# A change to a kernel

A Trainium2 kernel in Tile for eight cores. Each change is traced through the code before it is run; then its result is given, and at the end why.

## The inputs

From the reference program:

~~~python
kernel_name = 'mk_decoder_postln_d1_seqx_r4_f38077'
~~~

The reference program's inputs, by name, type and shape, before any split over the cores:

~~~text
x: bfloat16 [1, 2048, 256]
ctx_768: bfloat16 [1, 1601, 192]
L0_attn_Wr: bfloat16 [1024, 256]
L0_attn_br: bfloat16 [1024]
L0_attn_Wk: bfloat16 [1024, 256]
L0_attn_bk: bfloat16 [1024]
L0_attn_Wv: bfloat16 [1024, 256]
L0_attn_bv: bfloat16 [1024]
L0_attn_Wo: bfloat16 [256, 1024]
L0_attn_bo: bfloat16 [256]
L0_attn_time_decay: bfloat16 [1024]
L0_attn_U: bfloat16 [1024]
L0_xattn_ln1_g: bfloat16 [256]
L0_xattn_ln1_b: bfloat16 [256]
L0_xattn_ln2_g: bfloat16 [192]
L0_xattn_ln2_b: bfloat16 [192]
L0_xattn_Wq: bfloat16 [256, 256]
L0_xattn_bq: bfloat16 [256]
L0_xattn_Wk: bfloat16 [192, 256]
L0_xattn_bk: bfloat16 [256]
L0_xattn_Wv: bfloat16 [192, 256]
L0_xattn_bv: bfloat16 [256]
L0_xattn_Wo: bfloat16 [256, 256]
L0_xattn_bo: bfloat16 [256]
L0_ffn_w1: bfloat16 [1024, 256]
L0_ffn_conv_w: bfloat16 [1024, 1, 3]
L0_ffn_conv_b: bfloat16 [1024]
L0_ffn_w2: bfloat16 [256, 1024]
~~~

## The kernel

This version passes the check below.

~~~python
import math
import concourse.tile as tile
from concourse import bass, mybir
from concourse.masks import make_identity
AF = mybir.ActivationFunctionType
ALU = mybir.AluOpType
AX = mybir.AxisListType
F32 = mybir.dt.float32
BF = mybir.dt.bfloat16
F16 = mybir.dt.float16
CORES = ("core_a", "core_b", "hbm")
EPS = 1e-5
_E = math.exp(-1.0 / 12.0)
EPS_R = _E / 2.0
EPS_K = _E + 0.3 * 1.0 / 11.0
EPS_V = _E
E_LO = math.exp(-20.0)
E_HI = math.exp(10.0)
RND = 1536.0
def input_shard_spec():
    return {
        "L0_ffn_w1": (CORES, None),
        "L0_ffn_conv_w": (CORES, None, None),
        "L0_ffn_w2": (None, CORES),
    }
def kernel(tc, ins, outs):
    nc = tc.nc
    G = [list(range(8))]
    v, a, g, pe, sp = nc.vector, nc.scalar, nc.gpsimd, nc.tensor, nc.sync
    x_in = ins["x"][0]
    ctx = ins["ctx_768"][0]
    S = 1601
    ET = mybir.EngineType
    with tc.sbuf_pool(name="sb", bufs=1) as sb, tc.psum_pool(name="ps", bufs=8) as psp, tc.manual_schedule(
        engines={ET.PE, ET.DVE, ET.Activation, ET.SP, ET.Pool}
    ):
        def st(shape, dt, name):
            return sb.tile(shape, dt, name=name)
        def bank(shape, dt=F32):
            return psp.tile(shape, dt, name="b", tag="b")
        why = "pid < 8, and the factor (pid < 6) keeps the rows inside the context"
        pid_a = a.partition_id()
        x_nat = st([128, 2, 256], BF, "x_nat")
        x_ext = st([86, 3, 256], BF, "x_ext")
        xs = (pid_a > 0) * (pid_a * 256 - 1 - (pid_a > 6))
        xs = nc.s_assert_within(xs, 0, 2048 - 258, skip_runtime_bounds_check_because="pid < 8")
        a.dma_start(out=x_ext[:], in_=x_in[bass.ds(xs, 258), :].rearrange("(i p) c -> p i c", p=86))
        rows = st([64, 1024], BF, "rows")
        brr = st([128, 1024], BF, "brr")
        v.memset(rows[:], 0.0)
        ones = st([128, 512], BF, "ones")
        v.memset(ones[:], 1.0)
        v.memset(brr[:], 0.0)
        row = lambda n: ins[n][:].unsqueeze(0)
        a.preload_act_table_set("exp_and_others")
        a.dma_start(out=x_nat[:], in_=x_in[bass.ds(pid_a * 256, 256), :].rearrange("(i p) c -> p i c", p=128))
        wkT = st([128, 2, 1024], BF, "wkT")
        wvT = st([128, 2, 1024], BF, "wvT")
        wrT = st([128, 2, 1024], BF, "wrT")
        woT = st([128, 8, 256], BF, "woT")
        wq = st([128, 2, 256], BF, "wq")
        wqT = st([128, 2, 256], BF, "wqT")
        wkxT = st([128, 2, 256], BF, "wkxT")
        wvxT = st([128, 2, 192], BF, "wvxT")
        wvx = st([128, 2, 256], BF, "wvx")
        wox = st([128, 2, 256], BF, "wox")
        sp.dma_start(out=rows[0:64:32, :], in_=row("L0_attn_bk").to_broadcast([2, 1024]))
        sp.dma_start_transpose(out=wkT[:], in_=ins["L0_attn_Wk"][:, :])
        sp.dma_start_transpose(out=wvT[:], in_=ins["L0_attn_Wv"][:, :])
        sp.dma_start_transpose(out=wrT[:], in_=ins["L0_attn_Wr"][:, :])
        sp.dma_start_transpose(out=woT[:], in_=ins["L0_attn_Wo"][:, :])
        wkx = st([96, 2, 256], BF, "wkx")
        sp.dma_start(out=wq[:], in_=ins["L0_xattn_Wq"][:, :].rearrange("(c p) n -> p c n", p=128))
        sp.dma_start(out=wkx[:], in_=ins["L0_xattn_Wk"][:, :].rearrange("(c p) n -> p c n", p=96))
        sp.dma_start(out=wvx[:, 0, :], in_=ins["L0_xattn_Wv"][0:128, :])
        sp.dma_start(out=wvx[0:64, 1, :], in_=ins["L0_xattn_Wv"][128:192, :])
        sp.dma_start(out=wox[:], in_=ins["L0_xattn_Wo"][:, :].rearrange("(c p) n -> p c n", p=128))
        idb = st([128, 128], BF, "idb")
        make_identity(nc, idb[:])
        ioi = st([64, 256], mybir.dt.int32, "ioi")
        g.iota(ioi[:], pattern=[[1, 256]], base=-255, channel_multiplier=0)
        iop = st([64, 1], mybir.dt.int32, "iop")
        g.iota(iop[:], pattern=[[1, 1]], base=0, channel_multiplier=1)
        g.dma_start(out=rows[2:64:32, :], in_=row("L0_attn_time_decay").to_broadcast([2, 1024]))
        g.dma_start(out=rows[3:64:32, :], in_=row("L0_attn_time_decay").to_broadcast([2, 1024]))
        g.dma_start(out=rows[4:64:32, :], in_=row("L0_attn_bv").to_broadcast([2, 1024]))
        g.dma_start(out=rows[1:64:32, :], in_=row("L0_attn_U").to_broadcast([2, 1024]))
        pid_g = g.partition_id()
        c_nat = st([128, 2, 192], BF, "c_nat")
        def crows(full, last):
            val = (pid_g < 6) * (pid_g * 256 + (full - last)) + last
            return nc.s_assert_within(val, 0, last, skip_runtime_bounds_check_because=why)
        vecB = st([12, 128], BF, "vecB")
        col = lambda n, lo, k: ins[n][lo : lo + k * 128].rearrange("(r c) -> r c", c=128)
        g.dma_start(out=c_nat[0:65, 0, :], in_=ctx[bass.ds(crows(0, 1536), 65), :])
        g.dma_start(out=c_nat[65:128, 0, :], in_=ctx[bass.ds(crows(65, 1538), 63), :])
        g.dma_start(out=c_nat[:, 1, :], in_=ctx[bass.ds(crows(128, 1473), 128), :])
        w1s = st([128, 256], BF, "w1s")
        w2s = st([128, 2, 128], BF, "w2s")
        cws = st([128, 3], BF, "cws")
        g.dma_start(out=w1s[:], in_=ins["L0_ffn_w1"][:, :])
        g.dma_start(out=w2s[:], in_=ins["L0_ffn_w2"][:, :].rearrange("(c p) h -> p c h", p=128))
        g.dma_start(out=brr[0:1, :], in_=row("L0_attn_br"))
        g.dma_start(out=cws[:], in_=ins["L0_ffn_conv_w"][:, :, :].rearrange("h o k -> h (o k)"))
        dup = lambda n: ins[n][128:192].unsqueeze(0).to_broadcast([2, 64])
        g.dma_start(out=vecB[0:2, :], in_=col("L0_xattn_ln1_g", 0, 2))
        g.dma_start(out=vecB[2:4, :], in_=col("L0_xattn_ln1_b", 0, 2))
        g.dma_start(out=vecB[4:6, :], in_=col("L0_xattn_bq", 0, 2))
        g.dma_start(out=vecB[6:8, :], in_=col("L0_xattn_bv", 0, 2))
        sp.dma_start(out=vecB[8:9, :], in_=col("L0_xattn_ln2_g", 0, 1))
        sp.dma_start(out=vecB[9:10, :].rearrange("o (r c) -> o r c", r=2), in_=dup("L0_xattn_ln2_g").unsqueeze(0))
        sp.dma_start(out=vecB[10:11, :], in_=col("L0_xattn_ln2_b", 0, 1))
        sp.dma_start(out=vecB[11:12, :].rearrange("o (r c) -> o r c", r=2), in_=dup("L0_xattn_ln2_b").unsqueeze(0))
        brow = st([1, 1536], BF, "brow")
        sp.dma_start(out=brow[:, 0:256], in_=row("L0_attn_bo"))
        sp.dma_start(out=brow[:, 256:512], in_=row("L0_xattn_bo"))
        sp.dma_start(out=brow[:, 512:1536], in_=row("L0_ffn_conv_b"))
        scratch = bank([128, 512])
        def spin(n, w=376):
            for _ in range(n):
                pe.matmul(scratch[:, 72 : 72 + w], lhsT=ones[:, 0:128], rhs=ones[:, 0:w], start=True, stop=True)
        spin(7)
        idh = st([128, 128], F16, "idh")
        v.tensor_copy(idh[:], idb[:])
        ones32 = st([128, 128], F32, "ones32")
        v.memset(ones32[:], 1.0)
        neghalf = st([128, 2], F32, "neghalf")
        v.memset(neghalf[:], -0.5)
        pid_v = v.partition_id()
        tab = st([128, 16], F32, "tab")
        v.memset(tab[:, 0:8], 1.0)
        v.memset(tab[:, 8:16], 0.0)
        wvo = st([128, 2, 256], BF, "wvo")
        bvo = st([128, 256], BF, "bvo")
        v.memset(wvo[64:128, 1, :], 0.0)
        v.memset(bvo[:], 0.0)
        vp = st([128, 2, 257], BF, "vp")
        v.memset(vp[:, :, 256:257], 1.0)
        hp = st([128, 10, 4], BF, "hp")
        v.memset(hp[:], 0.0)
        mask = st([128, 8], F32, "mask")
        v.tensor_copy(mask[:], tab[:, bass.ds(8 - pid_v, 8)])
        kc = st([64, 1], F32, "kc")
        k8 = st([64, 8], F32, "k8")
        v.tensor_scalar(iop[:], iop[:], 31, None, op0=ALU.bitwise_and)
        v.tensor_reduce(k8[:, 5:6], mask[0:64, :], axis=AX.X, op=ALU.add)
        v.tensor_copy(kc[:], iop[:])
        v.tensor_scalar(k8[:, 5:6], k8[:, 5:6], 256.0, -1792.0, op0=ALU.mult, op1=ALU.add)
        v.tensor_scalar(k8[:, 0:1], kc[:], 2.0, None, op0=ALU.is_lt)
        v.tensor_scalar(k8[:, 1:2], kc[:], 1.0, -1.0, op0=ALU.is_equal, op1=ALU.mult)
        v.tensor_scalar(k8[:, 2:3], kc[:], 2.0, k8[:, 5:6], op0=ALU.is_equal, op1=ALU.mult)
        v.tensor_scalar(k8[:, 3:4], kc[:], 3.0, None, op0=ALU.is_equal)
        lk = st([64, 128], BF, "lk")
        lw = st([64, 256], BF, "lw")
        lv = st([64, 128], BF, "lv")
        v.tensor_scalar(k8[:, 7:8], kc[:], 4.0, None, op0=ALU.is_equal)
        v.tensor_tensor(k8[:, 6:7], k8[:, 0:1], k8[:, 7:8], op=ALU.add)
        v.tensor_scalar(k8[:, 6:7], k8[:, 6:7], -3.0e38, None, op0=ALU.mult)
        v.tensor_tensor(k8[:, 4:5], k8[:, 1:2], k8[:, 2:3], op=ALU.add)
        v.tensor_scalar(lk[:], ones[0:64, 0:128], k8[:, 0:1], None, op0=ALU.mult)
        v.tensor_scalar(lv[:], ones[0:64, 0:128], k8[:, 7:8], None, op0=ALU.mult)
        xT = st([128, 2, 260], BF, "xT")
        v.memset(xT[:, :, 0:260:259], 0.0)
        xo = nc.s_assert_within(pid_v * 0 + 1 + (pid_v > 6) - (pid_v < 1), 0, 2, skip_runtime_bounds_check_because="pid < 8")
        pxt = bank([128, 2, 512], BF)
        for c in range(2):
            for i in range(3):
                pe.transpose(pxt[:, c, i * 86 : (i + 1) * 86], x_ext[:, i, c * 128 : (c + 1) * 128], idb[0:86, 0:86])
        spin(4)
        v.tensor_copy(xT[:, :, 1:259], pxt[:, :, 0:258])
        xd = st([128, 2, 256], BF, "xd")
        xk = st([128, 2, 256], BF, "xk")
        xv = st([128, 2, 256], BF, "xv")
        xr = st([128, 2, 256], BF, "xr")
        def interp(o, e, lo, hi):
            v.scalar_tensor_tensor(o[:, :, lo:hi], xd[:, :, lo:hi], float(e), xT[:, :, bass.ds(xo + (2 + lo), hi - lo)], op0=ALU.mult, op1=ALU.add)
        v.tensor_tensor(xd[:], xT[:, :, bass.ds(xo, 256)], xT[:, :, bass.ds(xo + 2, 256)], op=ALU.subtract)
        interp(xk, EPS_K, 0, 128)
        v.tensor_scalar(rows[:], rows[:], k8[:, 6:7], None, op0=ALU.max)
        interp(xk, EPS_K, 128, 256)
        interp(xv, EPS_V, 0, 128)
        v.tensor_scalar(lw[:], ioi[:], k8[:, 3:4], k8[:, 4:5], op0=ALU.mult, op1=ALU.add)
        interp(xv, EPS_V, 128, 256)
        eu = st([128, 2, 1024], BF, "eu")
        ee = st([128, 2, 1024], BF, "ee")
        vv = st([128, 2, 1024], BF, "vv")
        ev = st([128, 2, 1024], BF, "ev")
        euv = st([128, 2, 1024], BF, "euv")
        bsl = [slice(0, 512), slice(512, 1024)]
        tsl = [slice(0, 128), slice(128, 256)]
        zk, zv = {}, {}
        def k_mm(i):
            for b in range(2):
                zk[i, b] = bank([128, 512])
                for c in range(2):
                    pe.matmul(zk[i, b][:], lhsT=xk[:, c, tsl[i]], rhs=wkT[:, c, bsl[b]], start=(c == 0), stop=False)
            for b in range(2):
                r = slice(32 * b, 32 * b + 5)
                pe.matmul(zk[i, b][:], lhsT=lk[r, :], rhs=rows[r, bsl[b]], start=False, stop=True)
        def w_mm(i):
            for b in range(2):
                r = slice(32 * b, 32 * b + 5)
                pe.matmul(zk[i, b][:], lhsT=lw[r, tsl[i]], rhs=rows[r, bsl[b]], start=False, stop=True, skip_group_check=True)
        def v_mm(i):
            for b in range(2):
                zv[i, b] = bank([128, 512])
                for c in range(2):
                    pe.matmul(zv[i, b][:], lhsT=xv[:, c, tsl[i]], rhs=wvT[:, c, bsl[b]], start=(c == 0), stop=False)
            for b in range(2):
                r = slice(32 * b, 32 * b + 5)
                pe.matmul(zv[i, b][:], lhsT=lv[r, :], rhs=rows[r, bsl[b]], start=False, stop=True)
        def clip(t, i):
            v.tensor_scalar(t[:, i, :], t[:, i, :], E_HI, E_LO, op0=ALU.min, op1=ALU.max)
        cst = st([128, 2, 6], F32, "cst")
        cmv = st([128, 2, 2], F32, "cmv")
        cve = st([128, 2], F32, "cve")
        crs = st([128, 2], F32, "crs")
        tots = st([128, 18], F32, "tots")
        k_mm(0)
        for b in range(2):
            a.activation(eu[:, 0, bsl[b]], zk[0, b][:], AF.Exp)
        k_mm(1)
        for b in range(2):
            a.activation(eu[:, 1, bsl[b]], zk[1, b][:], AF.Exp)
        v_mm(0)
        for i in range(2):
            v.bn_stats(cst[:, i, :], c_nat[:, i, :])
        for i in range(2):
            v.bn_aggr(cmv[:, i, :], cst[:, i, :])
        clip(eu, 0)
        v.tensor_scalar(cve[:], cmv[:, :, 1], EPS, None, op0=ALU.add)
        g.tensor_tensor(crs[:], cve[:], neghalf[:], op=ALU.pow)
        tri = st([128, 256], BF, "tri")
        g.memset(tri[:], 1.0)
        g.affine_select(
            out=tri[:], in_=tri[:], pattern=[[1, 256]], compare_op=ALU.is_gt, fill=0.0, base=0, channel_multiplier=-1
        )
        w_mm(0)
        w_mm(1)
        a.copy(vv[:, 0, bsl[0]], zv[0, 0][:])
        v_mm(1)
        for i in range(2):
            for b in range(2):
                a.activation(ee[:, i, bsl[b]], zk[i, b][:], AF.Exp)
        a.copy(vv[:, 1, bsl[0]], zv[1, 0][:])
        interp(xr, EPS_R, 0, 256)
        clip(eu, 1)
        v.tensor_copy(vv[:, 0, bsl[1]], zv[0, 1][:])
        xc = st([128, 2, 256], BF, "xc")
        for i in range(2):
            v.tensor_scalar(xc[:, i, 0:192], c_nat[:, i, :], cmv[:, i, 0:1], crs[:, i : i + 1], op0=ALU.subtract, op1=ALU.mult)
        v.tensor_copy(xc[:, :, 192:256], xc[:, :, 128:192])
        v.tensor_reduce(tots[:, 16:17], w1s[:], axis=AX.X, op=ALU.add, apply_absolute_value=True)
        v.tensor_reduce(tots[:, 17:18], w2s[:].rearrange("p c h -> p (c h)"), axis=AX.X, op=ALU.add, apply_absolute_value=True)
        g.tensor_tensor(euv[:, 0, :], eu[:, 0, :], vv[:, 0, :], op=ALU.mult)
        clip(ee, 0)
        v.tensor_tensor(ev[:, 0, :], ee[:, 0, :], vv[:, 0, :], op=ALU.mult)
        v.tensor_copy(vv[:, 1, bsl[1]], zv[1, 1][:])
        clip(ee, 1)
        v.tensor_tensor(ev[:, 1, :], ee[:, 1, :], vv[:, 1, :], op=ALU.mult)
        sig = st([128, 8, 256], BF, "sig")
        ptot = scratch[:, 464:480]
        def totals(q, src):
            for j in range(8):
                for i in range(2):
                    pe.matmul(
                        ptot[:, q * 8 + j : q * 8 + j + 1], lhsT=src[:, i, j * 128 : (j + 1) * 128], rhs=ones[:, 0:1],
                        start=(i == 0), stop=(i == 1),
                    )
        for j in range(0, 8, 2):
            if j == 6:
                totals(1, ee)
                totals(0, ev)
            z = bank([128, 2, 256])
            for h in range(2):
                js = slice((j + h) * 128, (j + h + 1) * 128)
                for c in range(2):
                    pe.matmul(z[:, h, :], lhsT=wrT[:, c, js], rhs=xr[:, c, :], start=(c == 0), stop=False)
                pe.matmul(z[:, h, :], lhsT=brr[:, js], rhs=ones[:, 0:256], start=False, stop=True)
            a.activation(sig[:, j : j + 2, :], z[:], AF.Tanh, scale=0.5)
        tot_all = st([128, 8, 18], F32, "tot_all")
        ctxT_all = st([128, 8, 512], BF, "ctxT_all")
        vp_all = st([128, 8, 514], BF, "vp_all")
        w1_all = st([128, 8, 768], BF, "w1_all")
        w2_all = st([128, 8, 256], BF, "w2_all")
        hl_all = st([128, 8, 4], BF, "hl_all")
        fin_all = [st([128, 8, 256], BF, "fin_all%d" % i) for i in range(2)]
        v.tensor_copy(tots[:, 0:16], ptot)
        pct = bank([128, 2, 256], BF)
        for i in range(2):
            for c in range(2):
                pe.transpose(pct[:, c, i * 128 : (i + 1) * 128], xc[:, i, c * 128 : (c + 1) * 128], idb[:])
        a.preload_act_table_set("natural_log_exp_and_others")
        with tc.collective(
            replica_groups=G,
            shared_outs=[tot_all[:], ctxT_all[:], vp_all[:], w1_all[:], w2_all[:], hl_all[:], fin_all[0][:], fin_all[1][:]],
            sems=8,
        ) as cc:
            def allgather(dst, src, k):
                inc = cc.remote_dma_broadcast_einops(dst[:], src, remote_sem=cc.sems[k], repeat="R p f -> S p R f")
                cc.wait_inc(cc.sems[k], inc, acquire=[dst[:]])
            allgather(tot_all, tots[:], 0)
            ab = []
            def ab_mm(j):
                js = slice(j * 128, (j + 1) * 128)
                t = bank([128, 2, 256])
                ab.append(t)
                for q, s1, s2 in ((1, ee, eu), (0, ev, euv)):
                    pe.matmul(t[:, q, :], lhsT=s1[:, 0, js], rhs=tri[:], start=True, stop=False)
                    pe.matmul(t[:, q, 128:256], lhsT=s1[:, 1, js], rhs=tri[:, 0:128], start=False, stop=False)
                    pe.matmul(t[:, q, 0:128], lhsT=s2[:, 0, js], rhs=idb[:], start=False, stop=False)
                    pe.matmul(t[:, q, 128:256], lhsT=s2[:, 1, js], rhs=idb[:], start=False, stop=True)
            cols = st([128, 12], F32, "cols")
            colb = st([128, 12], BF, "colb")
            ctxT = st([128, 2, 256], BF, "ctxT")
            tv = st([128, 4], BF, "tv")
            mw = st([128, 2, 256], BF, "mw")
            g2s = st([128, 2], F32, "g2s")
            us = st([128, 2], F32, "us")
            tmp = st([128, 16, 8], F32, "tmp")
            base = st([128, 16], F32, "base")
            wsum = st([128, 2], F32, "wsum")
            G1, B1, BQ, BV, G2, B2 = 0, 2, 4, 6, 8, 10
            v.tensor_tensor(euv[:, 1, :], eu[:, 1, :], vv[:, 1, :], op=ALU.mult)
            v.tensor_copy(ctxT[:], pct[:])
            allgather(ctxT_all, ctxT[:].rearrange("p c k -> p (c k)"), 1)
            ab_mm(0)
            ab_mm(1)
            for j in range(2, 8):
                ab_mm(j)
            v.tensor_tensor(
                tmp[:], tot_all[:, :, 0:16].rearrange("p r f -> p f r"), mask[:].unsqueeze(1).to_broadcast([128, 16, 8]), op=ALU.mult
            )
            v.tensor_reduce(base[:], tmp[:], axis=AX.X, op=ALU.add)
            v.tensor_reduce(wsum[:], tot_all[:, :, 16:18].rearrange("p r f -> p f r"), axis=AX.X, op=ALU.add)
            v.tensor_scalar(
                sig[:].rearrange("p j t -> p (j t)"), sig[:].rearrange("p j t -> p (j t)"), 0.5, 0.5, op0=ALU.mult, op1=ALU.add
            )
            lnB = st([128, 8, 256], F32, "lnB")
            rB = st([128, 8, 256], BF, "rB")
            rs = st([128, 8, 256], BF, "rs")
            P = st([128, 8, 256], BF, "P")
            def wo_mm(j):
                for i in range(2):
                    pe.matmul(
                        po[:, i, :], lhsT=P[:, j, tsl[i]], rhs=woT[:, j, :], start=False, stop=(j == 7), skip_group_check=True
                    )
            def ln_b(h):
                a.activation(lnB[:, h, :], ab[h][:, 1, :], AF.Ln, bias=base[:, 8 + h : 9 + h], scale=1.0)
            def exp_b(j):
                a.activation(rB[:, j : j + 2, :], lnB[:, j : j + 2, :], AF.Exp, scale=-1.0)
            def p_calc(j):
                v.tensor_tensor(rs[:, j : j + 2, :], rB[:, j : j + 2, :], sig[:, j : j + 2, :], op=ALU.mult)
                for h in (j, j + 1):
                    v.scalar_tensor_tensor(P[:, h, :], ab[h][:, 0, :], base[:, h : h + 1], rs[:, h, :], op0=ALU.add, op1=ALU.mult)
            pt = scratch[:, 452:456]
            pu = scratch[:, 456:458]
            pws = scratch[:, 450:452]
            wm = st([128, 2], F32, "wm")
            wi = st([128, 2], F32, "wi")
            pcb = scratch[:, 488:500].bitcast(BF)[:, 0:12]
            pe.transpose(pcb, vecB[:], idb[0:12, 0:12])
            po = bank([128, 2, 256])
            for i in range(2):
                pe.matmul(po[:, i, :], lhsT=ones[0:1, 0:128], rhs=brow[:, 0:256], start=(i == 0), stop=False, skip_group_check=True)
            for h in range(8):
                ln_b(h)
                if h > 0 and h % 2 == 0:
                    exp_b(h - 2)
                    p_calc(h - 2)
            exp_b(6)
            wo_mm(0)
            wo_mm(1)
            pwv = bank([128, 2, 192], BF)
            for e in range(2):
                es_ = slice(e * 128, (e + 1) * 128)
                for c in range(2):
                    pe.transpose(pwv[:, e, c * 128 : c * 128 + (128, 64)[c]], wvx[0 : (128, 64)[c], c, es_], idb[0 : (128, 64)[c], 0 : (128, 64)[c]])
            wo_mm(2)
            wo_mm(3)
            v.tensor_copy(cols[:], pcb)
            v.tensor_copy(colb[:], pcb)
            pwk = bank([128, 2, 192], BF)
            pwq = bank([128, 2, 256], BF)
            for e in range(2):
                es_ = slice(e * 128, (e + 1) * 128)
                for c in range(2):
                    pe.transpose(pwk[:, e, c * 96 : (c + 1) * 96], wkx[:, c, es_], idb[0:96, 0:96])
            wo_mm(4)
            wo_mm(5)
            for e in range(2):
                es_ = slice(e * 128, (e + 1) * 128)
                for c in range(2):
                    pe.transpose(pwq[:, e, c * 128 : (c + 1) * 128], wq[:, c, es_], idb[:])
            for e in range(2):
                for c in range(2):
                    pe.matmul(pt[:, e : e + 1], lhsT=wq[:, c, e * 128 : (e + 1) * 128], rhs=colb[:, B1 + c : B1 + c + 1], start=(c == 0), stop=(c == 1))
                pe.matmul(pt[:, 2 + e : 3 + e], lhsT=wvx[:, 0, e * 128 : (e + 1) * 128], rhs=colb[:, B2 : B2 + 1], start=True, stop=False)
                pe.matmul(pt[:, 2 + e : 3 + e], lhsT=wvx[0:64, 1, e * 128 : (e + 1) * 128], rhs=colb[0:64, B2 + 1 : B2 + 2], start=False, stop=True)
            pe.matmul(pws, lhsT=ones32[:], rhs=wsum[:], start=True, stop=True)
            a.copy(wvxT[:], pwv[:])
            a.copy(wkxT[:, :, 0:192], pwk[:])
            a.copy(wkxT[:, :, 192:256], pwk[:, :, 128:192])
            a.copy(wqT[:], pwq[:])
            p_calc(6)
            v.tensor_tensor(tv[:], pt, cols[:, BQ : BQ + 4], op=ALU.add)
            v.tensor_scalar(wm[:], pws, 1.0 / 262144.0, 1e-5, op0=ALU.mult, op1=ALU.max)
            v.reciprocal(wi[:], wm[:])
            v.tensor_scalar(g2s[:], cols[:, G2 : G2 + 2], 1.0 / 16.0, None, op0=ALU.mult)
            wo_mm(6)
            wo_mm(7)
            for c in range(2):
                for e in range(2):
                    pe.matmul(pu[:, c : c + 1], lhsT=wkxT[:, e, c * 128 : (c + 1) * 128], rhs=tv[:, e : e + 1], start=(e == 0), stop=(e == 1))
            pm = bank([128, 2, 256])
            for c in range(2):
                for e in range(2):
                    pe.matmul(pm[:, c, :], lhsT=wqT[:, e, c * 128 : (c + 1) * 128], rhs=wkxT[:, e, :], start=(e == 0), stop=(e == 1))
            pw = bank([128, 2, 256])
            for e in range(2):
                pe.matmul(pw[:, 0, :], lhsT=wvxT[:, e, 0:128], rhs=wox[:, e, :], start=(e == 0), stop=(e == 1))
            for e in range(2):
                pe.matmul(pw[0:64, 1, :], lhsT=wvxT[:, e, 128:192], rhs=wox[:, e, :], start=(e == 0), stop=(e == 1))
            pbv = bank([1, 256])
            for e in range(2):
                pe.matmul(pbv[:], lhsT=tv[:, 2 + e : 3 + e], rhs=wox[:, e, :], start=(e == 0), stop=False)
            pe.matmul(pbv[:], lhsT=ones[0:1, 0:1], rhs=brow[:, 256:512], start=False, stop=True)
            for c in range(2):
                a.activation(mw[:, c, :], pm[:, c, :], AF.Identity, scale=cols[:, G1 + c : G1 + c + 1])
            a.activation(wvo[:, 0, :], pw[:, 0, :], AF.Identity, scale=cols[:, G2 : G2 + 1])
            a.activation(wvo[0:64, 1, :], pw[0:64, 1, :], AF.Identity, scale=cols[0:64, G2 + 1 : G2 + 2])
            a.copy(bvo[0:1, :], pbv[:])
            def vp_mm(i):
                pe.matmul(pvp[:, i, :], lhsT=ctxT[:, 0, tsl[i]], rhs=wvo[:, 0, :], start=True, stop=False)
                pe.matmul(pvp[:, i, :], lhsT=ctxT[:, 1, tsl[i]], rhs=wvo[:, 1, :], start=False, stop=False)
                pe.matmul(pvp[:, i, :], lhsT=ones[:, 0:128], rhs=bvo[:], start=False, stop=True)
            def stats(r, name):
                s6 = st([128, 6], F32, name + "s6")
                mv = st([128, 2], F32, name + "mv")
                v.bn_stats(s6[:], r)
                v.bn_aggr(mv[:], s6[:])
                return mv
            wir = st([1, 128], BF, "wir")
            x1 = st([128, 2, 256], F32, "x1")
            x1hT = [st([128, 2, 128], BF, "x1hT%d" % i) for i in range(2)]
            r1 = [st([128, 256], F32, "r1_%d" % i) for i in range(2)]
            mv1, rst1x, rst1 = [], [], []
            x1h = [st([128, 256], BF, "x1h_%d" % i) for i in range(2)]
            qT = [[st([128, 128], BF, "qT%d%d" % (i, c)) for c in range(2)] for i in range(2)]
            q1 = st([128, 256], F16, "q1")
            cwf = st([128, 3], F32, "cwf")
            q1t = st([128, 3, 256], BF, "q1t")
            vv2 = [st([128, 2], F32, "vv2_%d" % i) for i in range(2)]
            for i in range(2):
                rst1x.append(st([128, 1], F32, "rst1x%d" % i))
                rst1.append(st([128, 1], F32, "rst1%d" % i))
                v.tensor_tensor(r1[i][:], po[:, i, :], x_nat[:, i, :], op=ALU.add)
                mv1.append(stats(r1[i][:], "l1_%d" % i))
                v.tensor_scalar(vv2[i][:, 1:2], mv1[i][:, 1:2], 1.0 + EPS, EPS * EPS, op0=ALU.mult, op1=ALU.add)
                g.tensor_tensor(rst1x[i][:], vv2[i][:, 1:2], neghalf[:, 0:1], op=ALU.pow)
            v.tensor_tensor(us[:], pu, g2s[:], op=ALU.mult)
            v.tensor_scalar(q1[:], w1s[:], wi[:, 0:1], RND, op0=ALU.mult, op1=ALU.add)
            v.tensor_scalar(x1h[0][:], r1[0][:], mv1[0][:, 0:1], rst1x[0][:], op0=ALU.subtract, op1=ALU.mult)
            v.tensor_scalar(q1[:], q1[:], RND - 1.0, RND + 1.0, op0=ALU.max, op1=ALU.min)
            v.tensor_copy(cwf[:], cws[:])
            v.tensor_scalar(wir[:], ones[0:1, 0:128], wi[0:1, 0:1], None, op0=ALU.mult)
            v.tensor_scalar(x1h[1][:], r1[1][:], mv1[1][:, 0:1], rst1x[1][:], op0=ALU.subtract, op1=ALU.mult)
            px1, pq = {}, {}
            def x1_t(i):
                px1[i] = bank([128, 2, 128], BF)
                for c in range(2):
                    pe.transpose(px1[i][:, c, :], x1h[i][:, c * 128 : (c + 1) * 128], idb[:])
                a.copy(x1hT[i][:], px1[i][:])
            def q_mm(i):
                for c2 in range(2):
                    pq[i, c2] = bank([128, 128])
                    for c in range(2):
                        pe.matmul(pq[i, c2][:], lhsT=mw[:, c, c2 * 128 : (c2 + 1) * 128], rhs=x1hT[i][:, c, :], start=(c == 0), stop=(c == 1))
                v.tensor_scalar(qT[i][0][:], pq[i, 0][:], g2s[:, 0:1], us[:, 0:1], op0=ALU.mult, op1=ALU.add)
                a.activation(qT[i][1][:], pq[i, 1][:], AF.Identity, scale=g2s[:, 1:2], bias=us[:, 1:2])
            spin(4)
            x1_t(0)
            pvp = bank([128, 2, 256])
            vp_mm(0)
            q_mm(0)
            vp_mm(1)
            x1_t(1)
            q_mm(1)
            a.copy(vp[:, :, 0:256], pvp[:])
            allgather(vp_all, vp[:].rearrange("p i n -> p (i n)"), 2)
            for k in range(3):
                v.tensor_scalar(q1t[:, k, :], q1[:], RND, cwf[:, k : k + 1], op0=ALU.subtract, op1=ALU.mult)
            pq1 = bank([128, 6, 128], BF)
            for k in range(3):
                for c in range(2):
                    pe.transpose(pq1[:, k * 2 + c, :], q1t[:, k, c * 128 : (c + 1) * 128], idb[:])
            w1t = st([128, 768], BF, "w1t")
            a.copy(w1t[:], pq1[:].rearrange("p k h -> p (k h)"))
            allgather(w1_all, w1t[:], 3)
            for i in range(2):
                v.tensor_scalar(vv2[i][:, 0:1], mv1[i][:, 1:2], EPS, None, op0=ALU.add)
                g.tensor_tensor(rst1[i][:], vv2[i][:, 0:1], neghalf[:, 0:1], op=ALU.pow)
            for i in range(2):
                g.tensor_scalar(x1[:, i, :], r1[i][:], mv1[i][:, 0:1], rst1[i][:], op0=ALU.subtract, op1=ALU.mult)
            q2 = st([128, 2, 128], F16, "q2")
            q2b = st([128, 2, 128], BF, "q2b")
            g.tensor_scalar(q2[:], w2s[:], wi[:, 1:2], RND, op0=ALU.mult, op1=ALU.add)
            g.tensor_scalar(q2[:], q2[:], RND - 1.0, RND + 1.0, op0=ALU.max, op1=ALU.min)
            g.tensor_scalar(q2b[:], q2[:], RND, None, op0=ALU.subtract)
            NCH = [512, 512, 512, S - 1536]
            NK = 13
            pT = st([128, NK, 256], BF, "pT")
            es = [st([128, 1664], BF, "es%d" % i) for i in range(2)]
            mx4 = [st([128, 4], F32, "mx4_%d" % i) for i in range(2)]
            nm = [st([128, 1], F32, "nm_%d" % i) for i in range(2)]
            tail = bank([128, 512])
            scs = [[None] * 4, [None] * 4]
            def score(i):
                def c0(n):
                    w = NCH[n]
                    if n < 3:
                        scs[i][n] = bank([128, 512])[:]
                        pe.matmul(
                            scs[i][n].rearrange("p (s k) -> p s k", s=2), lhsT=qT[i][0][:],
                            rhs=ctxT_all[:, 2 * n : 2 * n + 2, 0:256], start=True, stop=False,
                        )
                    else:
                        scs[i][n] = (tail if i == 0 else scratch)[:, 0:w]
                        pe.matmul(scs[i][n], lhsT=qT[i][0][:], rhs=ctxT_all[:, 6, 0:w], start=True, stop=False)
                def c1(n):
                    w = NCH[n]
                    h = slice(64 * (n % 2), 64 * (n % 2) + 64)
                    if n < 3:
                        pe.matmul(
                            scs[i][n].rearrange("p (s k) -> p s k", s=2), lhsT=qT[i][1][h, :],
                            rhs=ctxT_all[h, 2 * n : 2 * n + 2, 256:512], start=False, stop=True,
                        )
                    else:
                        pe.matmul(scs[i][n], lhsT=qT[i][1][h, :], rhs=ctxT_all[h, 6, 256 : 256 + w], start=False, stop=True)
                if i == 0:
                    order = ((c0, 0), (c1, 0), (c0, 1), (c1, 1), (c0, 2), (c0, 3), (c1, 2), (c1, 3))
                else:
                    order = ((c0, 3), (c1, 3), (c0, 0), (c0, 1), (c1, 0), (c1, 1), (c0, 2), (c1, 2))
                for f, n in order:
                    f(n)
            def smax(i):
                for n in ((0, 1, 2, 3), (3, 0, 1, 2))[i]:
                    v.reduce_max(mx4[i][:, n : n + 1], scs[i][n], axis=AX.X)
                v.tensor_reduce(nm[i][:], mx4[i][:], axis=AX.X, op=ALU.max, negate=True)
            def sexp(i):
                for n in range(4):
                    a.activation(es[i][:, n * 512 : n * 512 + NCH[n]], scs[i][n], AF.Exp, bias=nm[i][:], scale=1.0)
            score(0)
            smax(0)
            sexp(0)
            score(1)
            smax(1)
            pa = [None, None]
            pps = {}
            def trans(i, k4):
                ks = range(4 * k4, min(4 * k4 + 4, NK))
                pp = pps[i, k4] = bank([128, 4, 128], BF)
                for k in ks:
                    w = 128 if k < 12 else S - 1536
                    pe.transpose(pp[0:w, k - 4 * k4, :], es[i][:, k * 128 : k * 128 + w], idb[:])
            def pcopy(i, k4, f=v.tensor_copy):
                if k4 < 3:
                    f(pT[:, 4 * k4 : 4 * k4 + 4, tsl[i]], pps[i, k4][:])
                else:
                    f(pT[0 : S - 1536, 12, tsl[i]], pps[i, k4][0 : S - 1536, 0, :])
            def av(i, k4):
                if k4 == 0:
                    pa[i] = bank([128, 512])
                for k in range(4 * k4, min(4 * k4 + 4, NK)):
                    w = 128 if k < 12 else S - 1536
                    pe.matmul(
                        pa[i][:, 0:257], lhsT=pT[0:w, k, tsl[i]], rhs=vp_all[0:w, k // 2, (k % 2) * 257 : (k % 2) * 257 + 257],
                        start=(k == 0), stop=(k == NK - 1),
                    )
            xdq = [st([128, 256], BF, "xdq%d" % i) for i in range(2)]
            dd = [st([128, 256], F32, "dd%d" % i) for i in range(2)]
            rst2 = [st([128, 1], F32, "rst2_%d" % i) for i in range(2)]
            mxa = [st([128, 1], F32, "mxa%d" % i) for i in range(2)]
            def ln2a(i):
                rsum = st([128, 1], F32, "rsum%d" % i)
                r2 = st([128, 256], F32, "r2_%d" % i)
                s6 = st([128, 6], F32, "l2s6%d" % i)
                mv = st([128, 2], F32, "l2mv%d" % i)
                ve = st([128, 1], F32, "ve2_%d" % i)
                v.reciprocal(rsum[:], pa[i][:, 256:257])
                yield
                v.scalar_tensor_tensor(r2[:], pa[i][:, 0:256], rsum[:], x1[:, i, :], op0=ALU.mult, op1=ALU.add)
                yield
                v.bn_stats(s6[:], r2[:])
                yield
                v.bn_aggr(mv[:], s6[:])
                yield
                v.tensor_scalar(ve[:], mv[:, 1:2], EPS, None, op0=ALU.add)
                g.tensor_tensor(rst2[i][:], ve[:], neghalf[:, 0:1], op=ALU.pow)
                v.tensor_scalar(dd[i][:], r2[:], mv[:, 0:1], None, op0=ALU.subtract)
                yield
                v.tensor_reduce(mxa[i][:], dd[i][:], axis=AX.X, op=ALU.max, apply_absolute_value=True)
                yield
            def ln2b(i):
                m5 = st([128, 1], F32, "m5%d" % i)
                dq = st([128, 1], F32, "dq%d" % i)
                sc_ = st([128, 1], F32, "sq%d" % i)
                sr = st([128, 1], F32, "sr%d" % i)
                xq = st([128, 256], F16, "xq%d" % i)
                v.tensor_scalar(m5[:], mxa[i][:], rst2[i][:], 1e-5, op0=ALU.mult, op1=ALU.max)
                yield
                v.reciprocal(sc_[:], m5[:])
                v.tensor_scalar(dq[:], m5[:], 1.0 / 127.0, None, op0=ALU.mult)
                yield
                v.tensor_scalar(sr[:], sc_[:], 127.0, rst2[i][:], op0=ALU.mult, op1=ALU.mult)
                yield
                v.tensor_scalar(xq[:], dd[i][:], sr[:], RND, op0=ALU.mult, op1=ALU.add)
                yield
                v.tensor_scalar(xdq[i][:], xq[:], RND, dq[:], op0=ALU.subtract, op1=ALU.mult)
                yield
            def run(*gens):
                gens = list(gens)
                while gens:
                    for t in list(gens):
                        if next(t, StopIteration) is StopIteration:
                            gens.remove(t)
            for k4 in range(4):
                trans(0, k4)
            pcopy(0, 0, a.copy)
            sexp(1)
            a.preload_act_table_set("silu_and_others")
            for k4 in range(1, 4):
                pcopy(0, k4)
            av(0, 0)
            av(0, 1)
            trans(1, 0)
            pcopy(1, 0)
            av(0, 2)
            av(0, 3)
            trans(1, 1)
            pcopy(1, 1)
            av(1, 0)
            trans(1, 2)
            pcopy(1, 2, a.copy)
            trans(1, 3)
            pcopy(1, 3, a.copy)
            av(1, 1)
            run(ln2a(0))
            av(1, 2)
            av(1, 3)
            pq2 = bank([128, 2, 128], BF)
            for c in range(2):
                pe.transpose(pq2[:, c, :], q2b[:, c, :], idb[:])
            w2t = st([128, 256], BF, "w2t")
            a.copy(w2t[:], pq2[:].rearrange("p c h -> p (c h)"))
            allgather(w2_all, w2t[:], 4)
            w1v = w1_all[:].rearrange("p r (k h) -> p r k h", k=6)
            hb = [[bank([128, 512]) for _ in range(2)] for _ in range(2)]
            x2 = st([128, 2, 256], F32, "x2")
            x2T = st([128, 2, 258], BF, "x2T")
            hls = st([128, 4], BF, "hls")
            phl = scratch[:, 460:464]
            def tap(i, k, last, bs=(0, 1)):
                for b in bs:
                    for c in range(2):
                        pe.matmul(
                            hb[i][b][:].rearrange("p (r h) -> p r h", r=4), lhsT=x2T[:, c, i * 128 + k : i * 128 + k + 128],
                            rhs=w1v[:, 4 * b : 4 * b + 4, k * 2 + c, :], start=False, stop=(last and c == 1),
                        )
            for i in range(2):
                for b in range(2):
                    pe.matmul(hb[i][b][:], lhsT=wir[:], rhs=brow[:, 512 + 512 * b : 1024 + 512 * b], start=True, stop=False)
            def x2t(i):
                px = bank([128, 2, 128], BF)
                for c in range(2):
                    pe.transpose(px[:, c, :], xdq[i][:, c * 128 : (c + 1) * 128], idb[:])
                for c in range(2):
                    pe.matmul(phl[:, 2 * c + i : 2 * c + i + 1], lhsT=xdq[i][:, c * 128 : (c + 1) * 128], rhs=idb[:, 127 * i : 127 * i + 1], start=True, stop=True)
                a.copy(x2T[:, :, 1 + i * 128 : 129 + i * 128], px[:])
            spin(9)
            run(ln2a(1), ln2b(0))
            x2t(0)
            run(ln2b(1))
            tap(0, 1, False)
            x2t(1)
            v.tensor_copy(hls[:], phl)
            allgather(hl_all, hls[:], 5)
            for i in range(2):
                g.tensor_scalar(x2[:, i, :], dd[i][:], rst2[i][:], None, op0=ALU.mult)
            v.tensor_copy(hp[:, 1:9, :], hl_all[:])
            v.tensor_copy(x2T[:, :, 0:1], hp[:, bass.ds(pid_v, 1), :].rearrange("p s (c k) -> p (s c) k", c=2)[:, :, 1:2])
            v.tensor_copy(x2T[:, :, 257:258], hp[:, bass.ds(pid_v + 2, 1), :].rearrange("p s (c k) -> p (s c) k", c=2)[:, :, 0:1])
            tap(0, 2, False)
            tap(1, 1, False)
            tap(0, 0, True)
            for b in range(2):
                tap(1, 0, False, (b,))
                tap(1, 2, True, (b,))
            hs = [st([128, 1024], BF, "hs%d" % i) for i in range(2)]
            hq = [st([128, 1024], F16, "hq%d" % i) for i in range(2)]
            hqT = [st([128, 8, 128], BF, "hqT%d" % i) for i in range(2)]
            dqm = [st([128, 1], F32, "dqm%d" % i) for i in range(2)]
            mh = [st([128, 2], F32, "mh%d" % i) for i in range(2)]
            sch = [st([128, 1], F32, "sqh%d" % i) for i in range(2)]
            dqh = [st([128, 1], F32, "dqh%d" % i) for i in range(2)]
            mh1 = [st([128, 1], F32, "mh1%d" % i) for i in range(2)]
            def silu(i):
                for b in range(2):
                    a.activation(hs[i][:, bsl[b]], hb[i][b][:], AF.Silu, scale=wm[:, 0:1])
            def hmax(i, b):
                v.tensor_reduce(mh[i][:, b : b + 1], hs[i][:, bsl[b]], axis=AX.X, op=ALU.max, apply_absolute_value=True)
            def hscale(i):
                v.tensor_scalar(mh1[i][:], mh[i][:, 0:1], mh[i][:, 1:2], 1e-5, op0=ALU.max, op1=ALU.max)
                v.tensor_scalar(dqh[i][:], mh1[i][:], 1.0 / 127.0, None, op0=ALU.mult)
                v.reciprocal(sch[i][:], dqh[i][:])
            def hquant(i, b, f=v):
                if f is v:
                    v.tensor_scalar(hq[i][:, bsl[b]], hs[i][:, bsl[b]], sch[i][:], RND, op0=ALU.mult, op1=ALU.add)
                else:
                    a.activation(hq[i][:, bsl[b]], hs[i][:, bsl[b]], AF.Copy, scale=sch[i][:], bias=RND)
            ph, pf = {}, {}
            def ht(i):
                for b in range(2):
                    ph[i, b] = bank([128, 4, 128], F16)
                    for r in range(4):
                        pe.transpose(ph[i, b][:, r, :], hq[i][:, (4 * b + r) * 128 : (4 * b + r + 1) * 128], idh[:])
            def hcopy(i):
                v.tensor_scalar(hqT[i][:, 0:4, :], ph[i, 0][:], RND, None, op0=ALU.subtract)
                a.activation(hqT[i][:, 4:8, :], ph[i, 1][:], AF.Copy, bias=-RND)
            def w2_mm(i, rs=range(8)):
                if 0 in rs:
                    pf[i] = bank([128, 256])
                for r in rs:
                    pe.matmul(pf[i][:], lhsT=hqT[i][:, r, :], rhs=w2_all[:, r, :], start=(r == 0), stop=(r == 7))
            o = outs[0][0].rearrange("(r a p) c -> a p r c", p=128, a=2)
            def ln3(i):
                r3 = st([128, 256], F32, "r3_%d" % i)
                v.scalar_tensor_tensor(r3[:], pf[i][:], dqm[i][:], x2[:, i, :], op0=ALU.mult, op1=ALU.add)
                yield
                s6 = st([128, 6], F32, "l3s6%d" % i)
                mv = st([128, 2], F32, "l3mv%d" % i)
                v.bn_stats(s6[:], r3[:])
                yield
                v.bn_aggr(mv[:], s6[:])
                yield
                ve = st([128, 1], F32, "ve3_%d" % i)
                rst = st([128, 1], F32, "rst3_%d" % i)
                v.tensor_scalar(ve[:], mv[:, 1:2], EPS, None, op0=ALU.add)
                g.tensor_tensor(rst[:], ve[:], neghalf[:, 0:1], op=ALU.pow)
                yield
                fo = st([128, 256], BF, "fo%d" % i)
                v.tensor_scalar(fo[:], r3[:], mv[:, 0:1], rst[:], op0=ALU.subtract, op1=ALU.mult)
                allgather(fin_all[i], fo[:], 6 + i)
                sp.dma_start(out=o[i], in_=fin_all[i][:])
                yield
            silu(0)
            hmax(0, 0)
            hmax(0, 1)
            silu(1)
            hscale(0)
            hmax(1, 0)
            for b in range(2):
                hquant(0, b, a)
            hmax(1, 1)
            hscale(1)
            for b in range(2):
                hquant(1, b)
            for i in range(2):
                v.tensor_tensor(dqm[i][:], dqh[i][:], wm[:, 1:2], op=ALU.mult)
            ht(0)
            for b in range(2):
                a.activation(hqT[0][:, 4 * b : 4 * b + 4, :], ph[0, b][:], AF.Copy, bias=-RND)
            w2_mm(0, range(4))
            ht(1)
            hcopy(1)
            w2_mm(0, range(4, 8))
            w2_mm(1)
            t = [ln3(0), ln3(1)]
            for i in range(2):
                for _ in range(4):
                    next(t[i])
            run(*t)
~~~

## The check

Each version is built for the chip and then run in the instruction-level simulator with its race detector on. The run must end, and the outputs must be finite and agree with the reference within bounds. A version can fail by a data race, a semaphore race, a deadlock, NaN or inf, wrong values, a read of memory that it has not written, or a refusal by the build. The simulator fills memory that was never written with NaN and refuses most reads of bytes that still belong to an earlier tile. Tile gives a tile its slot at its first write; tiles of one tag take their slots in the order in which the code first writes them, while other ready work may be reordered; a deadlock over slots is found when the kernel is built.

## Change 1, to the kernel above

~~~diff
--- before.py
+++ after.py
@@ -2,6 +2,7 @@
 import concourse.tile as tile
 from concourse import bass, mybir
 from concourse.masks import make_identity
+from concourse.replica_groups import get_cc_xor_peer_info
 AF = mybir.ActivationFunctionType
 ALU = mybir.AluOpType
 AX = mybir.AxisListType
@@ -299,6 +300,17 @@
             def allgather(dst, src, k):
                 inc = cc.remote_dma_broadcast_einops(dst[:], src, remote_sem=cc.sems[k], repeat="R p f -> S p R f")
                 cc.wait_inc(cc.sems[k], inc, acquire=[dst[:]])
+            def peer(arm, rank):
+                return get_cc_xor_peer_info(arm.logical - arm.logical % 8 + rank, rank, node_id_4=arm.node_id_4)
+            def gather0(dst, src, k):
+                for arm in tc.SwitchCoreId([ET.Pool]):
+                    rank = arm.logical % 8
+                    p = peer(arm, rank)
+                    cc.remote_dma(
+                        dst[:, rank, :], src, remote_sem=cc.sems[k], pid=p.peer_pid, routing_id=p.peer_routing_id, dma_engine_mask=p.peer_dma_mask
+                    )
+                    if rank == 0:
+                        cc.wait_inc(cc.sems[k], sum(bin(peer(arm, r).peer_dma_mask).count("1") for r in range(8)), acquire=[dst[:]])
             allgather(tot_all, tots[:], 0)
             ab = []
             def ab_mm(j):
@@ -750,7 +762,7 @@
                 yield
                 fo = st([128, 256], BF, "fo%d" % i)
                 v.tensor_scalar(fo[:], r3[:], mv[:, 0:1], rst[:], op0=ALU.subtract, op1=ALU.mult)
-                allgather(fin_all[i], fo[:], 6 + i)
+                gather0(fin_all[i], fo[:], 6 + i)
                 sp.dma_start(out=o[i], in_=fin_all[i][:])
                 yield
             silu(0)
~~~

### Trace

1. The diff, hunk by hunk.
   - Hunk 1 imports `get_cc_xor_peer_info`. No buffer is touched.
   - Hunk 2 adds `peer` and `gather0` inside the collective. `gather0` opens a Pool switch over cores, sends `src` into `dst[:, rank, :]` of one peer, raises `cc.sems[k]`, and waits only where `rank == 0`.
   - Hunk 3 replaces the last `allgather(fin_all[i], fo[:], 6 + i)` by `gather0(...)`. It touches `fin_all[0]`, `fin_all[1]`, and semaphores 6 and 7. The store `sp.dma_start(out=o[i], in_=fin_all[i][:])` is unchanged and stands outside the switch. No PSUM bank or pool tag changes.

2. Names and build legality. `tc`, `cc`, `ET` and `G` exist where `gather0` is defined, and `ET.Pool` is in the set given to `manual_schedule`. `arm.logical`, `arm.node_id_4` and the `cc.remote_dma` arguments belong to library code whose definitions are left out. Nothing printed contradicts their use, so no refusal can be derived from them.

3. Who receives? `peer(arm, rank)` passes the core `arm.logical - arm.logical % 8 + rank` and the xor value `rank`.
   - First trip, rank 0: core 0 xor 0 is core 0, a send to itself.
   - Middle trip, rank 3: core 3 xor 3 is core 0.
   - Last trip, rank 7: core 7 xor 7 is core 0.

   With one group, `list(range(8))`, every send reaches core 0. The name `gather0` says the same.

4. Shapes. `fin_all[i]` is [128, 8, 256] BF, so `dst[:, rank, :]` is [128, 256] BF. `fo[:]` is [128, 256] BF, so the two match with no cast. Slots 0 to 7 are disjoint, 512 bytes per partition each, and together they fill all 4096 bytes per partition of core 0's tile. The order equals the sender's rank, which is the `r` index in `"(r a p) c -> a p r c"`. Core 0's values are therefore placed correctly.

5. Can the wait on core 0 pass early or never? The count is the sum over r = 0..7 of the set bits in each sender's `peer_dma_mask`. Each sender names that same mask in its `remote_dma`. The Trainium skill's page on DMA says each participating engine's last descriptor posts a strongly ordered +1 that lands after that engine's data. If the remote form posts one per masked engine, the total is exact and only full arrival meets it. How `remote_dma` counts is left out. No mismatch is visible, and semaphores 6 and 7 have one use each (indices 0 to 5 go to earlier gathers), so no other increment can meet the wait.

6. Order on core 0 between arrival and the store. The wait has `acquire=[dst[:]]`, and the later `sp.dma_start` reads `fin_all[i]`. That acquire is the tracked write, and the store follows it by dependency. The source `fo[:]` is written by the `v.tensor_scalar` just before, and each `fo` has its own name, so nothing overwrites it in flight. No race is found on core 0.

7. Neighbours on Pool. Before each switch stands `g.tensor_tensor(rst[:], ...)`. The final `run(*t)` takes generator 0 to its last yield, then generator 1. On core 0, Pool waits for the first half before it sends its second half. The other cores do not wait at all, so their sends for both halves go out regardless. Core 0's own first send precedes its wait. No cycle arises.

8. What did the removed allgather supply? `repeat="R p f -> S p R f"` wrote the blocks of all ranks R on each receiver S, and every core then executed `wait_inc` with an acquire. The change removes from cores 1 to 7 both the wait and the incoming data for `fin_all[0]` and `fin_all[1]`.

9. Is `fin_all` on cores 1 to 7 written by something else?
   - The allocation `fin_all = [st([128, 8, 256], BF, ...)]` writes nothing, and no memset names it.
   - `shared_outs` lists it but shows no write.
   - On core 3, the arm's `remote_dma` has `dst[:, 3, :]` as address, but `pid=p.peer_pid` lands the bytes on core 0. Core 3 does not even write its own slot locally.

   So on cores 1 to 7 all 4096 bytes per partition of each tile stay unwritten.

10. Is the tile still read there? `sp.dma_start(out=o[i], in_=fin_all[i][:])` is not under any arm or `rank == 0` test, so each of the eight cores issues it. On core 3 it copies all [128, 8, 256] elements of `fin_all[0]`, none ever written, into the output. The simulator holds NaN in such bytes. Both halves do this on seven cores, independent of schedule.

11. Does a line excuse those seven outputs? The kernel has `input_shard_spec` but no output spec, and each core writes the whole `outs[0][0]`. Whether only core 0's copy is compared is not printed. If it were, and if a DMA that moves unwritten bytes is tolerated, the version would pass. The check as stated refuses a read of memory that the version has not written and requires finite outputs, with no exception for a core.

12. Other places, briefly. The six earlier allgathers, the score path, and the FFN are untouched. If `outs` were one buffer shared by the eight cores, seven of them would overwrite core 0's good data with NaN, which is worse and not better.

13. Weighing. Core 0's path looks right in address, order and count. The certain fault is the unconditional store on cores 1 to 7, which reads `fin_all` tiles that nobody on those cores fills. The read is met first; NaN in the output (E) is its consequence if the read itself is not refused. The forecast is a read of never-written memory at `sp.dma_start(out=o[i], in_=fin_all[i][:])`, with some chance of a pass if only core 0's output counts.

Verdict before the run: it reads memory that it has not written, or goes out of bounds (chance of passing: 37 in 100).

### Result

The version read memory that it had not written, or went out of bounds.

~~~text
concourse.bass_interp.WorkerFailure: Worker process crashed during simulation: 2 (exit code 1), 3 (exit code 1), 4 (exit code 1), 5 (exit code 1), 6 (exit code 1), 7 (exit code 1), 8 (exit code 1)
Worker 2 raised RuntimeError: Attempt to read data for sbuf tensor fin_all0_400 (id: 69) accessed memory that's uninitialized
(The other workers' errors are in this exception's `raised`, and on stderr.)
~~~

## Trying a fix

Steps 9 and 10 found it. `fin_all0` in the message is the tile of `fin_all[0]`, read by `sp.dma_start`. The seven crashed workers, 2 to 8, are likely cores 1 to 7, whose tile no send fills. The store needs a guard for rank 0.

~~~diff
--- before.py
+++ after.py
@@ -764,5 +764,7 @@
                 v.tensor_scalar(fo[:], r3[:], mv[:, 0:1], rst[:], op0=ALU.subtract, op1=ALU.mult)
                 gather0(fin_all[i], fo[:], 6 + i)
-                sp.dma_start(out=o[i], in_=fin_all[i][:])
+                for arm in tc.SwitchCoreId([ET.SP]):
+                    if arm.logical % 8 == 0:
+                        sp.dma_start(out=o[i], in_=fin_all[i][:])
                 yield
             silu(0)
~~~

Only core 0 now reads `fin_all[0]` and `fin_all[1]`, and its store, after the Pool join, waits for the largest announced count, which is its own. Nothing on the other cores reads the tiles. Two risks are new: a second switch on SP whose other arms are empty, and outputs left unwritten on seven cores. If the check compares every core's output, the version fails; a gather to one core suggests that it does not, so passing is the likelier end. Chance of passing: 71 in 100.

The patched version passed the check.

The pass confirms that `fin_all` was read unfilled only on the cores that no send reaches, that the SP switch builds, and that core 0's store alone satisfies the check. It does not show what the outputs of cores 1 to 7 hold; the patched version was not run on a chip. The patch cures the fault and keeps the gather. It gives up the full output on those seven cores, which no printed line still writes.

## Why change 1 failed

The deciding rule, that no unwritten byte may be read, is in the check. The wait gave no protection on cores 1 to 7: a dependent after the join waits for the largest count over the arms, and the join pads the other arms up to it, so the store was released there with no data.

In the passing kernel the broadcast filled `fin_all` on every core. A chip (not run) would copy stale SBUF into the output on seven cores; whether that harms depends on whether those seven outputs are used or share a buffer with core 0's, which is not printed.

The trace in hindsight. Steps 9 and 10 decided it.

Step 7 is false where it says "Pool waits for the first half before it sends its second half". By default `wait_inc` executes nothing and holds no engine. Step 8 errs likewise in "every core then executed `wait_inc`". It also says that the change removes the wait from cores 1 to 7, but the join pads their count, so the store after it still waited. Step 7's "The other cores do not wait at all" errs in the same way if it is read of that store; their sends do go out regardless.

Steps 2 and 5 rested on left-out library code. The patched version's pass bears out the names and the mask sum in the simulator. It also settles step 11: core 0's store alone satisfies the check. Step 12's overwrite was conditional, and the patched version has no such stores.

To carry over. When an all-to-all broadcast becomes a gather to one core, check that every later read of the gathered tile is issued only on the receiving core, or on the other cores touches only bytes that something else has written there. A wait padded at the join supplies no data to the other cores.
